# A change to a kernel

A Trainium2 kernel in raw Bass. Each change is traced through the code before it is run; then its result is given, and at the end why.

## The inputs

From the reference program:

~~~python
kernel_name = 'mk_cond_seq_d4_seqx_r4_70ffb0'
~~~

The reference program's inputs, by name, type and shape:

~~~text
x: float32 [8, 512, 256]
cond_1024: float32 [8, 256]
condB_cfgscale: float32 [8]
L0_cond_wi: float32 [256, 256]
L0_cond_ni: float32 [256]
L0_cond_wf: float32 [256, 256]
L0_cond_nf: float32 [256]
L0_cond_wg: float32 [256, 256]
L0_cond_ng: float32 [256]
L0_cond_wo: float32 [256, 256]
L0_cond_no_: float32 [256]
L0_cond_gn: float32 [256]
L0_cond_wm1: float32 [2048, 256]
L0_cond_nm1: float32 [256]
L0_cond_wm2: float32 [256, 1024]
L0_cond_nm2: float32 [1024]
L0_cond_wa0: float32 [256, 256]
L0_cond_na0: float32 [256]
L0_cond_wa1: float32 [1792, 256]
L0_cond_na1: float32 [256]
L0_cond_wa2: float32 [256, 896]
L0_cond_na2: float32 [896]
L0_cond_wa3: float32 [1536, 256]
L0_cond_ba3: float32 [1536]
L0_cond_na3: float32 [256]
L0_cond_wr: float32 [1536]
L0_cond_wa4: float32 [1536, 1536]
L0_cond_ba4: float32 [1536]
L0_cond_na4: float32 [1536]
L1_cond_norm_in_w: float32 [256]
L1_cond_pre_w: float32 [256, 256]
L1_cond_harm_w: float32 [256, 16]
L1_cond_harm_b: float32 [256]
L1_cond_style_w: float32 [256, 256]
L1_cond_merge_w: float32 [256, 512]
L1_cond_merge_b: float32 [256]
L1_cond_ffn_w1: float32 [1024, 256]
L1_cond_ffn_b1: float32 [1024]
L1_cond_ffn_w2: float32 [256, 1024]
L1_cond_ffn_b2: float32 [256]
L1_cond_norm_out_w: float32 [256]
L2_cond_norm1_g: float32 [256]
L2_cond_norm1_b: float32 [256]
L2_cond_Wq: float32 [256, 256]
L2_cond_Wk: float32 [256, 256]
L2_cond_Wv: float32 [256, 256]
L2_cond_Wo: float32 [256, 256]
L2_cond_norm2_g: float32 [256]
L2_cond_norm2_b: float32 [256]
L2_cond_W1: float32 [256, 1024]
L2_cond_W2: float32 [1024, 256]
L2_cond_ada_W: float32 [256, 1536]
L2_cond_ada_b: float32 [1536]
L3_cond_Wm: float32 [256, 1536]
L3_cond_bm: float32 [1536]
L3_cond_Lam_re: float32 [64]
L3_cond_Lam_im: float32 [64]
L3_cond_B_re: float32 [64, 256]
L3_cond_B_im: float32 [64, 256]
L3_cond_C_re: float32 [256, 64]
L3_cond_C_im: float32 [256, 64]
L3_cond_D_diag: float32 [256]
L3_cond_log_step: float32 [64]
L3_cond_Wc: float32 [256, 512]
L3_cond_bc: float32 [512]
L3_cond_W1: float32 [256, 1024]
L3_cond_b1: float32 [1024]
L3_cond_W2: float32 [1024, 256]
L3_cond_b2: float32 [256]
~~~

## The kernel

This version passes the check below. Parts that the changes do not touch are left out, as marked.

~~~python
from contextlib import ExitStack
import concourse.bass as bass
from concourse import mybir
P = 128
ALU = mybir.AluOpType
ACT = mybir.ActivationFunctionType
AX = mybir.AxisListType
F32 = mybir.dt.float32
BF16 = mybir.dt.bfloat16
B, L, D = 8, 512, 256
T = L // P
KD = D // P
FF = 4 * D
KF = FF // P
ADA_H = 64 * ((int(D * 4.0 * 2 / 3) + 255) // 64)
# ... lines 16 to 19 left out
        self.sem = nc.alloc_semaphore(name)
        self.per, self.step, self.primed = per, step, primed
    def at(self, b, n):
        return b * (self.per * self.step) + (n + self.primed) * self.step
class Chain:
    def __init__(self, eng, sem, b=0, per=0):
        self.eng, self.sem, self.b, self.per, self.n = eng, sem, b, per, 0
    def link(self, instruction):
        self.n += 1
        instruction.then_inc(self.sem, 1)
        self.eng.wait_ge(self.sem, self.b * self.per + self.n if self.per else self.n)
# ... lines 31 to 39 left out
        part = self.tile[:, self.used:self.used + n]
# ... lines 41 to 47 left out
def tok(t):
    return slice(t * P, (t + 1) * P)
def tile_of(b, t):
    return bass.ds(b * (T * D) + t * D, D)
def mm(nc, out, pairs, **kw):
    for i, (w, m) in enumerate(pairs):
        last = nc.tensor.matmul(out, w, m, start=(i == 0), stop=(i == len(pairs) - 1), **kw)
    return last
def turn(nc, out, in_, ident):
    return nc.tensor.matmul(out, in_, ident, is_transpose=True, start=True, stop=True)
COND_W = [("wa0", KD, D), ("wa1", KD, 2 * ADA_H), ("wa2", ADA_H // P, D), ("wa3", KD, OUT6), ("wa4", OUT6 // P, OUT6)]
# ... lines 59 to 62 left out
        def sb(name, shape, dt=F32):
            return ctx.enter_context(nc.sbuf_tensor("qw_" + name, shape, dt))
# ... lines 65 to 69 left out
        src, at = [], 0
        for i, (_, k, n, _) in enumerate(groups):
# ... lines 72 to 140 left out
        def sb(name, shape, dt=F32):
            return ctx.enter_context(nc.sbuf_tensor("mb_" + name, shape, dt))
# ... lines 143 to 149 left out
        gate = sb("gate", [B, ADA_H])
        params = sb("params", [B, OUT6])
        xw, junk = sb("xw", [B, OUT6]), sb("junk", [B, OUT6])
        st = sb("st", [B, 5, 8])
# ... lines 154 to 249 left out
def layer0(nc, io, w, mean, ident, passed, mod0, x_res, x_loaded):
    with ExitStack() as ctx:
        def sb(name, shape, dt=F32):
            return ctx.enter_context(nc.sbuf_tensor("l0_" + name, shape, dt))
        def sem(name):
            return nc.alloc_semaphore("l0_" + name)
        def sig(name, per=T, step=1, primed=0):
            return Signal(nc, "l0_" + name, per, step, primed)
        DVE_TILES = (1, 3)
        w_ifg, w_o, w_m1, w_m2 = w["ifg"], w["wo"], w["wm1"], w["wm2"]
# ... lines 260 to 267 left out
        xn, mx, xn2, mx2 = sb("xn", [P, T, D]), sb("mx", [P, T, D]), sb("xn2", [P, T, D]), sb("mx2", [P, T, D])
# ... lines 269 to 278 left out
        add1, add2 = sb("add1", [P, T, D]), sb("add2", [P, T, D])
# ... lines 280 to 287 left out
        psum = ctx.enter_context(nc.psum_tensor("l0_psum", [P, 8, 512], F32))
# ... lines 289 to 298 left out
        xoq_ready, xo_turned, qoT_ready, yo_ready, add1_ready, x1_ready = (
            sig("xoq_ready"), sig("xo_turned"), sig("qoT_ready"), sig("yo_ready"), sig("add1_ready", primed=1), sig("x1_ready"))
        stats2, rstd2_ready, xn2_ready, mx2_ready, ssq2_ready, rms2_ready = (
# ... lines 302 to 305 left out
        hq_ready, h_turned, qhT_ready, y2_ready, add2_ready, x_ready = (
# ... lines 307 to 695 left out
def layer1(nc, io, ident, passed, x_res):
    H2 = io["c_harmonics"].shape[0]
    with ExitStack() as ctx:
        def sb(name, shape, dt=F32):
            return ctx.enter_context(nc.sbuf_tensor("l1_" + name, shape, dt))
        def sem(name):
            return nc.alloc_semaphore("l1_" + name)
        def sig(name, per=T, step=1, primed=0):
            return Signal(nc, "l1_" + name, per, step, primed)
# ... lines 705 to 718 left out
        xn, xb = sb("xn", [P, T, D]), sb("xb", [P, T, D])
# ... lines 720 to 725 left out
        hT, gu = sb("hT", [P, KD, L]), sb("gu", [P, KF, L])
        junk = sb("junk", [P, D])
        psum = ctx.enter_context(nc.psum_tensor("l1_psum", [P, 8, 512], F32))
# ... lines 729 to 731 left out
        ssq_ready, rstd_ready, xn_ready, turned, xT_ready = sig("ssq_ready"), sig("rstd_ready", 1), sig("xn_ready"), sig("turned", KD), sig("xT_ready", KD)
# ... lines 733 to 736 left out
        f1_ready, gu_ready, f2_ready, x_ready, xb_ready = sig("f1_ready", KF), sig("gu_ready", KF), sig("f2_ready"), sig("x_ready", primed=1), sig("xb_ready")
# ... lines 738 to 744 left out
        with nc.Block() as block:
# ... lines 746 to 760 left out
            def pool_stages(stages, b, nxt):
                pool = nc.gpsimd
                for stage, n in stages:
                    if stage in ("norm", "norm2"):
                        squares, counted, sums, root, ready, steps = (
# ... lines 766 to 800 left out
            def act_stages(stages, b, nxt):
                act = nc.scalar
                for stage, n in stages:
# ... lines 804 to 810 left out
                    elif stage in ("turn", "turn2"):
                        source, bank, dst, ready = (turned, 4, xT, xT_ready) if stage == "turn" else (turned2, 2, hT, hT_ready)
# ... lines 813 to 844 left out
            def pe_stages(stages, b, nxt):
                pe = nc.tensor
                for stage, n in stages:
                    if stage in ("turn", "turn2"):
                        source, src, bank, done = (xn_ready, xn, 4, turned) if stage == "turn" else (yn_ready, y, 2, turned2)
# ... lines 850 to 904 left out
            def dve_stages(stages, b, nxt):
                dve = nc.vector
                for stage, n in stages:
# ... lines 908 to 947 left out
                    elif stage == "f2":
                        dve.wait_ge(f2_ready.sem, f2_ready.at(b, n + 1))
                        dve.wait_ge(xb_ready.sem, xb_ready.at(b, n + 1))
                        dve.tensor_tensor(x_res[:, tile_of(b, n)], psum[:, n % 2, 0:D], xb[:, n, :], ALU.add).then_inc(x_ready.sem, 1)
            @block.vector
            def _(dve):
                dve.sem_inc(x_ready.sem, 1)
# ... lines 955 to 982 left out
HEADS, HD = 16, D // 16
SROWS = 6 * HD
MROWS = 3
HGROUP = 4
NG = HEADS // HGROUP
UNITS = HEADS * T
BLOCK = 2 * HD
VSTEP = HD + 1
PRE = 3 * HD
# ... lines 992 to 1065 stand in the diff
            return ctx.enter_context(nc.sbuf_tensor("l2_" + name, shape, dt))
        def sem(name):
            return nc.alloc_semaphore("l2_" + name)
        def sig(name, per=T, step=1):
            return Signal(nc, "l2_" + name, per, step)
        w_qkv, w_o, w_1, w_2 = sb("w_qkv", [P, KD, 3 * D]), sb("w_o", [P, KD, D]), sb("w_1", [P, KD, FF]), sb("w_2", [P, KF, D])
        gate = [sb("gate1", [P, D]), sb("gate2", [P, D])]
# ... lines 1073 to 1076 left out
        half, mx, rd = small(T), small(T, HEADS), small(T, HGROUP)
        cos, sin = sb("cos", [P, T, HD]), sb("sin", [P, T, HD])
        identb = sb("identb", [P, P], BF16)
        qT = [sb(f"qT{i}", [SROWS + MROWS, HEADS, L], BF16) for i in range(2)]
        kT = [sb(f"kT{i}", [SROWS + MROWS, HEADS, L], BF16) for i in range(2)]
        v = [sb(f"v{i}", [P, T, VSTEP * HEADS + BLOCK - VSTEP]) for i in range(2)]
        prob = sb("prob", [P, 2, T, L])
        gu = sb("gu", [P, KF, L])
        early = sb("early", [P, 2, 8, L], BF16)
        part = sb("part", [P, 2, HEADS, 3, HD], BF16)
# ... lines 1087 to 1093 stand in the diff
        flat_gu = gu[:].rearrange("p a b -> p (a b)")
        flat_early = prob[:].rearrange("p a t l -> p (a t l)")
        w_ada = flat_gu[:, 0:KD * OUT6].rearrange("p (k n) -> p k n", k=KD)
# ... lines 1097 to 1100 left out
        loaded, front_loaded, w_o_loaded, mlp_loaded, silu_ready, mod_done, rows_done, rows_ready, rows_stored, mod_ready = (
            sem("loaded"), sem("front_loaded"), sem("w_o_loaded"), sem("mlp_loaded"), sem("silu_ready"), sem("mod_done"), sem("rows_done"),
            sem("rows_ready"), sem("rows_stored"), sem("mod_ready"))
# ... lines 1104 to 1110 stand in the diff
        nm_loaded = sig("nm_loaded", NG * MROWS, 16)
# ... lines 1112 to 1118 stand in the diff
        def bf(a):
            return psum[:, a, :].bitcast(BF16)
        def x_tile(e, t):
            return x_res[:, (e * T + t) * D:(e * T + t + 1) * D]
        def turns():
            for b in range(-1, B + 1):
# ... lines 1125 to 1130 stand in the diff
                pre = "L2_cond_"
                sp.dma_start(condT.rearrange("p (k b) -> p k b", k=KD), io["condT"].rearrange("(k p) b -> p k b", p=P)).then_inc(loaded, 16)
                sp.dma_start(w_ada, io[pre + "ada_W"].rearrange("(k p) n -> p k n", p=P)).then_inc(loaded, 16)
                sp.dma_start(b_ada, io[pre + "ada_b_col"]).then_inc(loaded, 16)
                for i in range(2):
                    sp.dma_start(b_gate[:, i * D:(i + 1) * D], row_of(io[pre + "ada_b"])[:, (3 * i + 2) * D:(3 * i + 3) * D].to_broadcast([B, D])).then_inc(loaded, 16)
                for i, name in enumerate(("norm1_g", "norm1_b", "norm2_g", "norm2_b")):
                    sp.dma_start(norms[:, i, :], io[pre + name + "_col"]).then_inc(loaded, 16)
                for i, name in enumerate(("Wq", "Wk", "Wv")):
# ... lines 1140 to 1142 left out
                sp.dma_start(w_o[:], io[pre + "Wo"].rearrange("(k p) n -> p k n", p=P)).then_inc(w_o_loaded, 16)
                sp.dma_start(w_1[:], io[pre + "W1"].rearrange("(k p) n -> p k n", p=P)).then_inc(mlp_loaded, 16)
                sp.dma_start(w_2[:], io[pre + "W2"].rearrange("(k p) n -> p k n", p=P)).then_inc(mlp_loaded, 16)
# ... lines 1146 to 1148 left out
                for stage, n, e in turns():
                    if stage in ("gate1", "gate2"):
# ... lines 1151 to 1154 left out
                        sp.dma_start(gate[i][:], mod2[e:e + 1, i * D:(i + 1) * D].to_broadcast([P, D])).then_inc(gate_loaded[i].sem, 16)
                    elif stage == "dup":
                        sp.wait_ge(early_ready.sem, early_ready.at(e, T * (n + 1)))
                        if e >= 2:
                            sp.wait_ge(st_ready.sem, st_ready.at(e - 2, UNITS))
                        cols = slice(n * (L // 2), (n + 1) * (L // 2))
                        for i, copies in enumerate((Q_ROWS, K_ROWS)):
                            for to, at, many in copies:
                                for odd in range(2):
                                    sp.dma_start((qT, kT)[i][e % 2][to:to + many, odd:HEADS:2, cols],
                                                 early[odd * PRE + at:odd * PRE + at + many, i, :, cols]).then_inc(dup_loaded.sem, 16)
                    elif stage == "nkeep":
                        sp.wait_ge(nT_ready.sem, nT_ready.at(e, n + 1))
                        for j in range(MROWS):
                            sp.dma_start(qT[e % 2][SROWS + j:SROWS + j + 1, n * HGROUP:(n + 1) * HGROUP, :],
                                         nT[j * HGROUP:(j + 1) * HGROUP, :]).then_inc(nm_loaded.sem, 16)
            @block.gpsimd
            def _(pool):
                nc.gpsimd.memset(half[:], -0.5).then_inc(half_ready, 1)
                nc.gpsimd.tensor_copy(identb[:], ident[:]).then_inc(identb_ready, 1)
                pool.wait_ge(half_ready, 1)
                step = Chain(pool, pool_step)
                for stage, n, e in (("ln1", 0, 0), ("ones", 0, 0), *turns()):
# ... lines 1178 to 1181 left out
                        pool.sem_inc(ones_ready, 1)
                    elif stage in ("ln1", "stats2"):
                        counted, moments, var, root, ready = ((stats, mv1, var1, rstd1, rstd_ready) if stage == "ln1" else (stats2, mv2, var2, rstd2, rstd2_ready))
# ... lines 1185 to 1194 stand in the diff
                nc.scalar.activation(cT.rearrange("p k b -> p (k b)"), condT, ACT.Silu).then_inc(silu_ready, 1)
                for stage, n, e in turns():
                    if stage == "st":
                        s, j = n // HGROUP, n % HGROUP
# ... lines 1199 to 1201 left out
                        elif j == 0 and s == 0:
                            act.wait_ge(mod_ready, 1)
                            act.wait_ge(rows_stored, 16)
                        act.activation(prob[:, s % 2, j, :], psum[:, 2 + n % 2, :], ACT.Exp, scale=float(HD) ** -0.5).then_inc(exp_ready.sem, 1)
                    elif stage == "keep":
# ... lines 1207 to 1209 left out
                        act.activation(ou[:], psum[:, 4, :], ACT.Copy).then_inc(ou_ready.sem, 1)
                    elif stage == "onturn":
                        act.wait_ge(on_turned.sem, on_turned.at(e, n + 1))
                        act.activation(turned_over[:, n, :], psum[:, 6 - n, :], ACT.Copy).then_inc(onT_ready.sem, 1)
# ... lines 1214 to 1217 left out
                    elif stage == "f1":
                        act.wait_ge(f1_ready.sem, f1_ready.at(e, n + 1))
                        act.activation(gu[:, n, :], psum[:, 5 + n % 2, :], ACT.Gelu).then_inc(gu_ready.sem, 1)
                    elif stage == "turn":
                        if e == 0 and n == 0:
                            act.wait_ge(mod_ready, 1)
                        act.wait_ge(turned.sem, turned.at(e, n + 1))
                        act.activation(xT[:, n, :], psum[:, 6 + n, :], ACT.Identity, scale=scale1[:, n, e:e + 1],
                                       bias=shift1[:, n, e:e + 1]).then_inc(xT_ready.sem, 1)
                    elif stage == "qkv":
                        act.wait_ge(qkv_ready.sem, qkv_ready.at(e, n + 1))
                        if n == 0 and e >= 2:
                            act.wait_ge(pv_ready.sem, pv_ready.at(e - 2, NG * T))
                        elif n == 0 and e == 0:
# ... lines 1232 to 1244 stand in the diff
                for j in range(6 * KD):
                    last = mm(nc, psum[:, 0, j * B:(j + 1) * B], [(w_ada[:, k, tok(j)], cT[:, k, :]) for k in range(KD)])
                last.then_inc(mod_done, 1)
                for i in range(2):
                    last = mm(nc, psum[0:B, 1, i * D:(i + 1) * D], [(cT[:, k, :], w_ada[:, k, (3 * i + 2) * D:(3 * i + 3) * D]) for k in range(KD)])
                last.then_inc(rows_done, 1)
                for stage, n, e in turns():
                    if stage == "st":
                        s, j = n // HGROUP, n % HGROUP
# ... lines 1254 to 1257 left out
                        head = s // T * HGROUP + j
                        pe.matmul(psum[:, 2 + n % 2, :], kT[e % 2][:, head, tok(s % T)], qT[e % 2][:, head, :], start=True, stop=True).then_inc(st_ready.sem, 1)
                    elif stage == "pv":
                        g, kt = n // T, n % T
                        pe.wait_ge(exp_ready.sem, exp_ready.at(e, HGROUP * (n + 1)))
                        if kt == 0 and (g or e):
                            pe.wait_ge(ou_ready.sem, ou_ready.at(e, g))
                        for j in range(HGROUP):
                            at = (g * HGROUP + j) * VSTEP
# ... lines 1267 to 1269 left out
                    elif stage == "outurn":
                        pe.wait_ge(ou_ready.sem, ou_ready.at(e, n + 1))
                        if n == 0 and e:
                            pe.wait_ge(gu_ready.sem, gu_ready.at(e - 1, KF))
# ... lines 1274 to 1280 stand in the diff
                            last = turn(nc, psum[:, value_bank(n), tok(t)], ou[:, tok(t)], ident[:])
                        last.then_inc(ou_turned.sem, 1)
                    elif stage == "onturn":
                        pe.wait_ge(on_ready.sem, on_ready.at(e, 2 * (n + 1)))
                        for t in range(T):
                            last = turn(nc, psum[:, 6 - n, tok(t)], tokens[:, t, tok(n)], ident[:])
                        last.then_inc(on_turned.sem, 1)
                    elif stage == "proj":
                        if n == 0:
# ... lines 1290 to 1298 stand in the diff
                        else:
                            pe.wait_ge(hT_ready.sem, hT_ready.at(e, n))
                        for t in range(T):
                            last = turn(nc, psum[:, 5, tok(t)], tokens[:, t, tok(n)], ident[:])
                        last.then_inc(turned2.sem, 1)
                    elif stage == "f1":
# ... lines 1305 to 1308 left out
                        elif n == 1:
                            if e + 2 < B:
                                pe.wait_ge(r_ready.sem, r_ready.at(e + 2, T))
                            pe.wait_ge(on_ready.sem, on_ready.at(e, NG))
                        else:
                            pe.wait_ge(gu_ready.sem, gu_ready.at(e, n - 1))
                        mm(nc, psum[:, 5 + n % 2, :], [(w_1[:, k, tok(n)], turned_over[:, k, :]) for k in range(KD)]).then_inc(f1_ready.sem, 1)
                    elif stage == "f2":
# ... lines 1317 to 1326 stand in the diff
                        if n == 0:
                            pe.wait_ge(xn_ready.sem, xn_ready.at(e, T))
# ... lines 1329 to 1335 stand in the diff
                    elif stage == "qkv":
                        if n == 0:
# ... lines 1338 to 1361 stand in the diff
                            if e:
# ... lines 1363 to 1368 stand in the diff
                                  start=True, stop=True).then_inc(s_ready.sem, 1)
                    elif stage == "nturn":
                        pe.wait_ge(npart_ready.sem, npart_ready.at(e, n + 1))
                        if n or e:
# ... lines 1373 to 1378 stand in the diff
            @block.vector
            def _(dve):
                step = Chain(dve, dve_step)
                def norm(e, bn, moments, counted, before=None):
                    for t in range(T):
                        if before is not None:
                            dve.wait_ge(before.sem, before.at(e, t + 1))
                        last = dve.bn_stats(bn[:, t, :], x_tile(e, t))
# ... lines 1387 to 1389 left out
                def normed(e, dst, moments, root, ready, done):
                    dve.wait_ge(ready.sem, ready.at(e, 1))
                    for t in range(T):
                        dve.tensor_scalar(dst[:, t, :], x_tile(e, t), moments[:, t, 0:1], root[:, t:t + 1], ALU.subtract, ALU.mult).then_inc(done.sem, 1)
# ... lines 1394 to 1408 left out
                dve.sem_inc(mod_ready, 1)
                for stage, n, e in turns():
                    if stage == "s":
                        dve.wait_ge(s_ready.sem, s_ready.at(e, n + 1))
                        dve.tensor_reduce(mx[:, n % T, n // T:n // T + 1], psum[:, n % 2, :], AX.X, ALU.max).then_inc(max_ready.sem, 1)
                    elif stage == "npart":
                        heads = mx[:, :, n * HGROUP:(n + 1) * HGROUP]
                        dve.wait_ge(max_ready.sem, max_ready.at(e, 16 * (n + 1)))
                        if n or e:
                            dve.wait_ge(n_turned.sem, n_turned.at(e, n))
                        step.link(dve.tensor_scalar(npart[:, :, 0, :], heads, -1.0, None, ALU.mult))
                        step.link(dve.scalar_tensor_tensor(out=nres[:, :, 0, :], in0=heads, scalar=-1.0, in1=npart[:, :, 0, :], op0=ALU.mult, op1=ALU.subtract))
                        step.link(dve.tensor_copy(npart[:, :, 1, :], nres[:, :, 0, :]))
                        step.link(dve.tensor_tensor(nres[:, :, 1, :], nres[:, :, 0, :], npart[:, :, 1, :], ALU.subtract))
                        dve.tensor_copy(npart[:, :, 2, :], nres[:, :, 1, :]).then_inc(npart_ready.sem, 1)
                    elif stage == "nkeep":
                        dve.wait_ge(n_turned.sem, n_turned.at(e, n + 1))
                        if n or e:
                            dve.wait_ge(nm_loaded.sem, nm_loaded.at(e, MROWS * n))
                        dve.tensor_copy(nT[:], bf(7)[0:MROWS * HGROUP, 512:1024]).then_inc(nT_ready.sem, 1)
                    elif stage == "divide":
                        dve.wait_ge(ou_turned.sem, ou_turned.at(e, n + 1))
                        heads = psum[:, value_bank(n), :].rearrange("p (t j c) -> p t j c", t=T, j=HGROUP)
                        step.link(dve.reciprocal(rd[:], heads[:, :, :, HD]))
# ... lines 1433 to 1446 stand in the diff
                        normed(e, tokens, mv2, rstd2, rstd2_ready, xn2_ready)
                    elif stage == "end":
# ... lines 1449 to 1463 stand in the diff
                        if n or e:
                            dve.wait_ge(parts_ready.sem, parts_ready.at(e, n))
                        qk = psum[:, 6, :].rearrange("p (h d) -> p h d", d=HD)
                        pairs = psum[:, 6, :].rearrange("p (h d e) -> p h e d", d=HD // 2, e=2)
                        dve.tensor_tensor(rc, qk, cos[:, n:n + 1, :].to_broadcast([P, 2 * HEADS, HD]), ALU.mult)
                        for i in range(2):
                            sin_t = sin[:, n:n + 1, i * HD // 2:(i + 1) * HD // 2].to_broadcast([P, 2 * HEADS, HD // 2])
# ... lines 1471 to 1477 stand in the diff
                            dve.wait_ge(qk_turned.sem, qk_turned.at(e, 2 * n))
                        step.link(dve.tensor_copy(high, rc))
                        step.link(dve.tensor_tensor(rc, rc, high, ALU.subtract))
                        step.link(dve.tensor_copy(low, rc))
                        step.link(dve.tensor_tensor(rc, rc, low, ALU.subtract))
                        dve.tensor_copy(rest, rc).then_inc(parts_ready.sem, 1)
# ... lines 1484 to 1486 left out
DOUBLINGS = L.bit_length() - 1
def layer3(nc, io, ident, passed, x_res, out):
    with ExitStack() as ctx:
        def sb(name, shape, dt=F32):
            return ctx.enter_context(nc.sbuf_tensor("l3_" + name, shape, dt))
        def sem(name):
            return nc.alloc_semaphore("l3_" + name)
        def sig(name, per=T, step=1, primed=0):
            return Signal(nc, "l3_" + name, per, step, primed)
        w_1, w_2, b_1, b_2 = sb("w_1", [P, KD, FF]), sb("w_2", [P, KF, D]), sb("b_1", [P, KF]), sb("b_2", [P, D])
# ... lines 1497 to 1503 left out
        psum = ctx.enter_context(nc.psum_tensor("l3_psum", [P, 8, 512], F32))
        with ExitStack() as s:
# ... lines 1506 to 1524 left out
            with nc.Block() as block:
                @block.sync
                def _(sp):
# ... lines 1528 to 1541 left out
                    for i in range(2):
                        sp.dma_start(b_gate[:, i, :], row_of(io[pre + "bm"])[:, (3 * i + 2) * D:(3 * i + 3) * D].to_broadcast([P, D])).then_inc(loaded, 16)
# ... lines 1544 to 1659 left out
        xn, xT, hn, hT = sb("xn", [P, T, D]), sb("xT", [P, KD, L]), sb("hn", [P, T, D]), sb("hT", [P, KD, L])
        wc, ws, v, cv, sv = sb("wc", [P, L]), sb("ws", [P, L]), sb("v", [P, L]), sb("cv", [P, L]), sb("sv", [P, L])
        add, add2 = sb("add", [P, T, D]), sb("add2", [P, T, D])
        gu = sb("gu", [P, KF, L])
        stats, rstd_ready, xn_ready, turned, xT_ready = sig("stats"), sig("rstd_ready", 1), sig("xn_ready"), sig("turned", KD), sig("xT_ready", KD)
        bu_ready, v_ready, cv_ready, sv_ready = sig("bu_ready", 2), sig("v_ready", 1), sig("cv_ready", 1), sig("sv_ready", 1)
        s5_ready, add1_ready, x1_ready = sig("s5_ready"), sig("add1_ready"), sig("x1_ready")
        stats2, rstd2_ready, xn2_ready, turned2, hT_ready = sig("stats2"), sig("rstd2_ready", 1), sig("xn2_ready"), sig("turned2", KD), sig("hT_ready", KD)
        f1_ready, gu_ready, f2_ready, add2_ready, y_ready, stored = (
# ... lines 1669 to 1675 left out
        with nc.Block() as block:
# ... lines 1677 to 1683 left out
            def pool_stages(stages, b, nxt):
                pool = nc.gpsimd
                for stage, n in stages:
                    if stage in ("norm", "norm2"):
                        counted, ready, steps = (stats, rstd_ready, pool_step) if stage == "norm" else (stats2, rstd2_ready, pool_step2)
# ... lines 1689 to 1716 left out
            def act_stages(stages, b, nxt):
                act = nc.scalar
                for stage, n in stages:
                    if stage in ("turn", "turn2"):
                        source, bank, dst, ready, scale, shift = (
# ... lines 1722 to 1782 left out
            def dve_stages(stages, b, nxt):
                dve = nc.vector
                for stage, n in stages:
                    if stage in ("norm", "norm2"):
                        counted, ready, dst, done, steps = (
# ... lines 1788 to 1829 left out
def build(nc, io, out, layers=(0, 1, 2, 3)):
    with ExitStack() as ctx:
        def sb(name, shape, dt=F32):
            return ctx.enter_context(nc.sbuf_tensor("k_" + name, shape, dt))
# ... lines 1834 to 1838 left out
        if 0 in layers:
            with ExitStack() as l0:
# ... lines 1841 to 1855 left out
                first = len(COND_W)
# ... lines 1857 to 1934 left out
~~~

## The check

Each version is built for the chip and then run in the instruction-level simulator with its race detector on. The run must end, and the outputs must be finite and agree with the reference within bounds. A version can fail by a data race, a semaphore race, a deadlock, NaN or inf, wrong values, a read of memory that it has not written, or a refusal by the build. The simulator fills memory that was never written with NaN and refuses most reads of bytes that still belong to an earlier tile.

## Change 1, to the kernel above

~~~diff
--- before.py
+++ after.py
@@ -992,74 +992,79 @@
 Q_ROWS = ((0, 0, 48), (48, 16, 16), (64, 0, 32))
 K_ROWS = ((0, 0, 32), (32, 16, 16), (48, 0, 48))
 COPIES = 2 * (len(Q_ROWS) + len(K_ROWS))
-BURST = 21
 def attention_order(b):
-    after = [[] for _ in range(UNITS)]
-    def put(slot, *items):
-        after[slot].extend(items)
-    prev, nxt, late = b - 1, b + 1, b + 2
-    now = 0 <= b < B
+    places = []
+    def put(at, *items):
+        places.append((at, len(places), items))
+    prev, old, nxt, late = b - 1, b - 2, b + 1, b + 2
+    now, last = 0 <= b < B, prev == B - 1
+    if now:
+        for n in range(UNITS):
+            put(n, ("st", n, b))
+            if n % HGROUP == 1 and n >= HGROUP:
+                put(n + 0.1, ("pv", n // HGROUP - 1, b))
+    if nxt < B:
+        put(0.3, ("turn", 0, nxt), ("turn", 1, nxt))
     if prev >= 0:
-        put(1, ("pv", NG * T - 1, prev))
-        put(2, ("gate2", 0, prev))
-        put(3, ("keep", NG - 1, prev))
-        put(4, ("outurn", NG - 1, prev))
-        put(5, ("divide", NG - 1, prev))
+        put(1.1, ("pv", NG * T - 1, prev))
+        put(2.1, ("keep", NG - 1, prev))
+        put(3.1, ("outurn", NG - 1, prev), ("divide", NG - 1, prev))
+        put(4.1, ("onturn", 1, prev))
+        put(6.1, ("proj", 0, prev), ("proj", 1, prev), ("mix", 0, prev))
+        put(10.3, ("proj", 2, prev), ("proj", 3, prev), ("mix", 1, prev))
+        put(11.1, ("stats2", 0, prev))
+        put(14.4, ("hn", 0, prev))
+        put(15.5, ("turn2", 0, prev))
+        put(17.5, ("turn2", 1, prev))
+        put(20.5, ("gate2", 0, prev))
+    if now:
+        put(2.2, ("nturn", 2, b))
+        put(3.4, ("nkeep", 2, b))
     if nxt < B:
-        put(0, ("turn", 0, nxt), ("turn", 1, nxt))
-        for t in range(T):
-            put(2 + 4 * t, ("qkv", t, nxt))
-            put(7 + 4 * t, ("qkturn", t, nxt))
-        put(12, ("dup", 0, nxt))
-        put(20, ("dup", 1, nxt))
-    if prev >= 0:
-        put(6, ("onturn", 1, prev))
-        for t in range(T):
-            put(8 + t, ("proj", t, prev), ("mix", t, prev))
-        put(12, ("stats2", 0, prev))
-        put(14, ("hn", 0, prev))
-        put(16, ("turn2", 0, prev))
-        put(17, ("turn2", 1, prev))
+        for t, (qkv, rope, split, qturn, kturn) in enumerate(((3.5, 3.6, 6.2, 8.3, 9.4), (7.5, 7.6, 9.6, 12.3, 13.4),
+                                                              (11.5, 11.6, 14.5, 16.3, 17.4), (15.3, 15.6, 18.3, 19.3, 21.4))):
+            put(qkv, ("qkv", t, nxt))
+            put(rope, ("rope", t, nxt))
+            put(split, ("split", t, nxt))
+            put(qturn, ("qturn", t, nxt))
+            put(kturn, ("kturn", t, nxt))
+        put(13.5, ("dup", 0, nxt))
+        put(21.5, ("dup", 1, nxt))
+    for e, first, at in ((old, 2, (0.4, 2.4, 4.4, 8.5, 12.5, 14.3, 16.5, 18.5)), (prev, 0, (24, 27, 30, 33, 39, 44, 48, 52)), (prev, 2, (60, 61, 62, 63, 64, 65, 66, 67))):
+        if not 0 <= e < B or (first == 2 and (e == B - 1) != (at[0] == 60)):
+            continue
+        for n, where in enumerate(at):
+            put(where + 0.6, ("f2", first * 4 + n, e))
+            if n % 4 == 3:
+                put(where + 0.9, ("end", first + n // 4, e))
     for n in range(KF):
         if prev >= 0:
-            put(BURST, ("f1", n, prev))
+            put(22 + n / 100, ("f1", n, prev))
         if now:
-            put(BURST, ("s", 48 + 2 * n, b), ("s", 49 + 2 * n, b))
+            put(22 + n / 100, ("s", 48 + 2 * n, b), ("s", 49 + 2 * n, b))
     if now:
-        put(BURST, ("npart", NG - 1, b))
-        put(BURST + 2, ("nturn", NG - 1, b))
-        put(BURST + 3, ("nkeep", NG - 1, b))
+        put(22.2, ("npart", NG - 1, b))
+        put(24.3, ("nturn", NG - 1, b))
+        put(25.3, ("nkeep", NG - 1, b))
         for g in range(NG - 1):
-            put(16 * g + 19, ("keep", g, b))
-            put(16 * g + 23, ("outurn", g, b))
-            put(16 * g + 25, ("divide", g, b))
-        put(30, ("gate1", 0, b))
-        put(42, ("onturn", 0, b))
+            put(16 * g + 18.7, ("keep", g, b))
+            put(16 * g + 23.4, ("outurn", g, b))
+            put(16 * g + 24.4, ("divide", g, b))
+        put(30.7, ("gate1", 0, b))
+        put(42.4, ("onturn", 0, b))
     if nxt < B:
         for n in range(48):
-            slot = BURST + 1 + n * 41 // 48
-            put(slot, ("s", n, nxt))
+            at = 22.5 + n * 40 / 48
+            put(at, ("s", n, nxt))
             if n % 16 == 15:
-                put(slot, ("npart", n // 16, nxt))
-                put(min(slot + 2, UNITS - 1), ("nturn", n // 16, nxt))
-                put(min(slot + 3, UNITS - 1), ("nkeep", n // 16, nxt))
-    if prev >= 0:
-        for n in range(4 * T):
-            slot = BURST + 2 + n * 39 // 16
-            put(slot, ("f2", n, prev))
-            if n % 4 == 3:
-                put(slot + 1, ("end", n // 4, prev))
+                put(at, ("npart", n // 16, nxt))
+                if n < 47:
+                    put(at + 2, ("nturn", n // 16, nxt))
+                    put(at + 3, ("nkeep", n // 16, nxt))
     if late < B:
-        put(57, ("ln1", 0, late))
-        put(61, ("xn", 0, late))
-    order = []
-    for i in range(UNITS):
-        if now:
-            order.append(("st", i, b))
-            if i % HGROUP == 1 and i >= HGROUP:
-                order.append(("pv", i // HGROUP - 1, b))
-        order.extend(after[i])
-    return order
+        put(56.8, ("ln1", 0, late))
+        put(60.8, ("xn", 0, late))
+    return [item for _, _, items in sorted(places, key=lambda place: place[:2]) for item in items]
 def layer2(nc, io, ident, nT, mod2, x_res):
     with ExitStack() as ctx:
         def sb(name, shape, dt=F32):
@@ -1087,7 +1092,7 @@
         xn, xT = sb("xn", [P, T, D]), sb("xT", [P, KD, L])
         rc, rs = (xn[:, 2 * i:2 * i + 2, :].rearrange("p a (h d) -> p (a h) d", d=HD) for i in range(2))
         tokens, turned_over = sb("tokens", [P, T, D]), sb("turned_over", [P, KD, L])
-        ou, add = sb("ou", [P, L]), sb("add", [P, 2, D])
+        ou, add1, add2 = sb("ou", [P, L]), sb("add1", [P, 2, D]), sb("add2", [P, D])
         nres = sb("nres", [P, T, 2, HGROUP])
         npart = sb("npart", [P, T, MROWS, HGROUP], BF16)
         psum = ctx.enter_context(nc.psum_tensor("l2_psum", [P, 8, 512], F32))
@@ -1104,7 +1109,7 @@
         half_ready, identb_ready, ones_ready = sem("half_ready"), sem("identb_ready"), sem("ones_ready")
         gate_loaded = [sig("gate1_loaded", 1, 16), sig("gate2_loaded", 1, 16)]
         stats, rstd_ready, xn_ready, turned, xT_ready = sig("stats"), sig("rstd_ready", 1), sig("xn_ready"), sig("turned", KD), sig("xT_ready", KD)
-        qkv_ready, v_ready, r_ready, parts_ready = sig("qkv_ready"), sig("v_ready"), sig("r_ready"), sig("parts_ready")
+        qkv_ready, v_ready, r_ready, roped, parts_ready = sig("qkv_ready"), sig("v_ready"), sig("r_ready"), sig("roped"), sig("parts_ready")
         qk_turned, early_ready, dup_loaded = sig("qk_turned", 2 * T), sig("early_ready", 2 * T), sig("dup_loaded", 2 * COPIES, 16)
         s_ready, max_ready, npart_ready, n_turned, nT_ready = (
             sig("s_ready", UNITS), sig("max_ready", UNITS), sig("npart_ready", NG), sig("n_turned", NG), sig("nT_ready", NG))
@@ -1112,7 +1117,7 @@
         st_ready, exp_ready, pv_ready = sig("st_ready", UNITS), sig("exp_ready", UNITS), sig("pv_ready", NG * T)
         ou_ready, ou_turned, on_ready = sig("ou_ready", NG), sig("ou_turned", NG), sig("on_ready", NG)
         on_turned, onT_ready = sig("on_turned", KD), sig("onT_ready", KD)
-        proj_ready, add1_ready, x1_ready = sig("proj_ready"), sig("add1_ready"), sig("x1_ready")
+        proj_ready, add1_ready, x1_ready = sig("proj_ready"), sig("add1_ready", 2), sig("x1_ready")
         stats2, rstd2_ready, xn2_ready, turned2, hT_ready = sig("stats2"), sig("rstd2_ready", 1), sig("xn2_ready"), sig("turned2", KD), sig("hT_ready", KD)
         f1_ready, gu_ready, f2_ready, add2_ready, x_ready = sig("f1_ready", KF), sig("gu_ready", KF), sig("f2_ready"), sig("add2_ready"), sig("x_ready")
         dve_step, pool_step = sem("dve_step"), sem("pool_step")
@@ -1125,6 +1130,8 @@
                 yield from attention_order(b)
         def value_bank(g):
             return 5 if g == NG - 1 else 6
+        def mlp_bank(e, t):
+            return 5 + t % 2 if e == B - 1 else 5 if t < 2 else 1
         with nc.Block() as block:
             @block.sync
             def _(sp):
@@ -1185,10 +1192,13 @@
                         pool.wait_ge(counted.sem, counted.at(e, T))
                         step.link(pool.tensor_scalar(var[:], moments[:, :, 1], 1.0, 1e-5, ALU.mult, ALU.add))
                         pool.tensor_tensor(root[:], var[:], half[:], ALU.pow).then_inc(ready.sem, 1)
-                    elif stage in ("mix", "end"):
-                        source, ready = (add1_ready, x1_ready) if stage == "mix" else (add2_ready, x_ready)
-                        pool.wait_ge(source.sem, source.at(e, n + 1))
-                        pool.tensor_tensor(x_tile(e, n), x_tile(e, n), add[:, n % 2, :], ALU.add).then_inc(ready.sem, 1)
+                    elif stage == "mix":
+                        pool.wait_ge(add1_ready.sem, add1_ready.at(e, n + 1))
+                        for t in range(2):
+                            pool.tensor_tensor(x_tile(e, 2 * n + t), x_tile(e, 2 * n + t), add1[:, t, :], ALU.add).then_inc(x1_ready.sem, 1)
+                    elif stage == "end":
+                        pool.wait_ge(add2_ready.sem, add2_ready.at(e, n + 1))
+                        pool.tensor_tensor(x_tile(e, n), x_tile(e, n), add2[:], ALU.add).then_inc(x_ready.sem, 1)
             @block.scalar
             def _(act):
                 act.wait_ge(loaded, 16 * 9)
@@ -1232,13 +1242,13 @@
                             act.wait_ge(ones_ready, 1)
                         values = v[e % 2][:, n, 0:HEADS * VSTEP].rearrange("p (h c) -> p h c", c=VSTEP)[:, :, 0:HD]
                         act.activation(values, psum[:, 7, 0:D].rearrange("p (h d) -> p h d", h=HEADS), ACT.Copy).then_inc(v_ready.sem, 1)
-                    elif stage == "qkturn":
+                    elif stage in ("qturn", "kturn"):
+                        i = 0 if stage == "qturn" else 1
                         if n == 0 and e:
                             act.wait_ge(dup_loaded.sem, dup_loaded.at(e, 0))
-                        for i in range(2):
-                            act.wait_ge(qk_turned.sem, qk_turned.at(e, 2 * n + i + 1))
-                            act.activation(early[0:2 * PRE, i, :, tok(n)], bf(i)[0:2 * PRE, :].rearrange("p (h n) -> p h n", h=8),
-                                           ACT.Copy).then_inc(early_ready.sem, 1)
+                        act.wait_ge(qk_turned.sem, qk_turned.at(e, 2 * n + i + 1))
+                        act.activation(early[0:2 * PRE, i, :, tok(n)], bf(0)[0:2 * PRE, :].rearrange("p (h n) -> p h n", h=8),
+                                       ACT.Copy).then_inc(early_ready.sem, 1)
             @block.tensor
             def _(pe):
                 pe.wait_ge(silu_ready, 1)
@@ -1274,7 +1284,7 @@
                         elif n == 0:
                             pe.wait_ge(r_ready.sem, r_ready.at(e + 1, T))
                         elif n == NG - 1 and e:
-                            pe.wait_ge(add2_ready.sem, add2_ready.at(e - 1, T))
+                            pe.wait_ge(add2_ready.sem, add2_ready.at(e - 1, 2))
                         elif n == 2:
                             pe.wait_ge(onT_ready.sem, onT_ready.at(e, 1))
                         for t in range(T):
@@ -1290,9 +1300,9 @@
                             pe.wait_ge(onT_ready.sem, onT_ready.at(e, KD))
                             if e == 0:
                                 pe.wait_ge(w_o_loaded, 16)
-                        if n:
-                            pe.wait_ge(add1_ready.sem, add1_ready.at(e, n))
-                        mm(nc, psum[:, 5, 0:D], [(turned_over[:, k, tok(n)], w_o[:, k, :]) for k in range(KD)]).then_inc(proj_ready.sem, 1)
+                        elif n == 2:
+                            pe.wait_ge(add1_ready.sem, add1_ready.at(e, 1))
+                        mm(nc, psum[:, 5, n % 2 * D:(n % 2 + 1) * D], [(turned_over[:, k, tok(n)], w_o[:, k, :]) for k in range(KD)]).then_inc(proj_ready.sem, 1)
                     elif stage == "turn2":
                         if n == 0:
                             pe.wait_ge(xn2_ready.sem, xn2_ready.at(e, T))
@@ -1317,10 +1327,14 @@
                         t, q = n // 4, n % 4
                         if n == 0:
                             pe.wait_ge(gu_ready.sem, gu_ready.at(e, KF))
-                        if q == 0 and t:
+                        elif q == 0 and e == B - 1:
+                            pe.wait_ge(add2_ready.sem, add2_ready.at(e, t - 1))
+                        elif q == 0 and t == 2:
+                            pe.wait_ge(max_ready.sem, max_ready.at(min(e + 2, B - 1), 48 if e + 2 < B else UNITS))
+                        elif q == 0:
                             pe.wait_ge(add2_ready.sem, add2_ready.at(e, t))
                         for f in (2 * q, 2 * q + 1):
-                            last = pe.matmul(psum[:, 5, 0:D], gu[:, f, tok(t)], w_2[:, f, :], start=(f == 0), stop=(f == KF - 1))
+                            last = pe.matmul(psum[:, mlp_bank(e, t), 0:D], gu[:, f, tok(t)], w_2[:, f, :], start=(f == 0), stop=(f == KF - 1))
                         if q == 3:
                             last.then_inc(f2_ready.sem, 1)
                     elif stage == "turn":
@@ -1329,7 +1343,7 @@
                             if e >= 2:
                                 pe.wait_ge(on_ready.sem, on_ready.at(e - 2, NG - 1))
                         elif e:
-                            pe.wait_ge(nT_ready.sem, nT_ready.at(e - 1, NG - 1))
+                            pe.wait_ge(nT_ready.sem, nT_ready.at(e - 1, NG - 2))
                         for t in range(T):
                             last = turn(nc, psum[:, 6 + n, tok(t)], xn[:, t, tok(n)], ident[:])
                         last.then_inc(turned.sem, 1)
@@ -1338,24 +1352,29 @@
                             pe.wait_ge(xT_ready.sem, xT_ready.at(e, KD))
                             if e == 0:
                                 pe.wait_ge(front_loaded, 16 * 5)
+                            else:
+                                pe.wait_ge(nT_ready.sem, nT_ready.at(e - 1, NG - 1))
                         else:
                             pe.wait_ge(r_ready.sem, r_ready.at(e, n))
                             pe.wait_ge(v_ready.sem, v_ready.at(e, n))
                         mm(nc, psum[:, 6, :], [(xT[:, k, tok(n)], w_qkv[:, k, 0:2 * D]) for k in range(KD)])
                         mm(nc, psum[:, 7, 0:D], [(xT[:, k, tok(n)], w_qkv[:, k, 2 * D:3 * D]) for k in range(KD)]).then_inc(qkv_ready.sem, 1)
-                    elif stage == "qkturn":
-                        pe.wait_ge(parts_ready.sem, parts_ready.at(e, n + 1))
-                        if n == 0 and e:
-                            pe.wait_ge(max_ready.sem, max_ready.at(e - 1, 48))
-                        elif n == 0:
-                            pe.wait_ge(identb_ready, 1)
-                            pe.wait_ge(mod_ready, 1)
-                        for i in range(2):
+                    elif stage in ("qturn", "kturn"):
+                        i = 0 if stage == "qturn" else 1
+                        if i:
+                            pe.wait_ge(early_ready.sem, early_ready.at(e, 2 * n + 1))
+                        else:
+                            pe.wait_ge(parts_ready.sem, parts_ready.at(e, n + 1))
                             if n:
-                                pe.wait_ge(early_ready.sem, early_ready.at(e, 2 * (n - 1) + i + 1))
-                            for h in range(HEADS // 2):
-                                last = turn(nc, bf(i)[0:2 * PRE, tok(h)], part[:, i, 2 * h:2 * h + 2, :, :].rearrange("p h a d -> p (h a d)"), identb[:])
-                            last.then_inc(qk_turned.sem, 1)
+                                pe.wait_ge(early_ready.sem, early_ready.at(e, 2 * n))
+                            elif e:
+                                pe.wait_ge(max_ready.sem, max_ready.at(e - 1, 48))
+                            else:
+                                pe.wait_ge(identb_ready, 1)
+                                pe.wait_ge(mod_ready, 1)
+                        for h in range(HEADS // 2):
+                            last = turn(nc, bf(0)[0:2 * PRE, tok(h)], part[:, i, 2 * h:2 * h + 2, :, :].rearrange("p h a d -> p (h a d)"), identb[:])
+                        last.then_inc(qk_turned.sem, 1)
                     elif stage == "s":
                         if n == 0:
                             pe.wait_ge(dup_loaded.sem, dup_loaded.at(e, 2 * COPIES))
@@ -1363,6 +1382,8 @@
                                 pe.wait_ge(max_ready.sem, max_ready.at(e - 1, UNITS))
                         elif n == 48:
                             pe.wait_ge(early_ready.sem, early_ready.at(min(e + 1, B - 1), 2 * T))
+                            if e >= 2:
+                                pe.wait_ge(add2_ready.sem, add2_ready.at(e - 2, T))
                         if n >= 2:
                             pe.wait_ge(max_ready.sem, max_ready.at(e, n - 1))
                         pe.matmul(psum[:, n % 2, :], qT[e % 2][0:SROWS, n // T, tok(n % T)], kT[e % 2][0:SROWS, n // T, :],
@@ -1373,6 +1394,8 @@
                             pe.wait_ge(nT_ready.sem, nT_ready.at(e, n))
                         front = e + 1 if n == NG - 1 else e
                         pe.wait_ge(v_ready.sem, v_ready.at(min(front, B - 1), T))
+                        if n == 2 and e + 1 < B:
+                            pe.wait_ge(xT_ready.sem, xT_ready.at(e + 1, KD))
                         for t in range(T):
                             last = turn(nc, bf(7)[0:MROWS * HGROUP, 512 + t * P:512 + (t + 1) * P], npart[:, t, :, :].rearrange("p a h -> p (a h)"), identb[:])
                         last.then_inc(n_turned.sem, 1)
@@ -1433,14 +1456,13 @@
                         dve.tensor_tensor(tokens[:, :, n * HGROUP * HD:(n + 1) * HGROUP * HD].rearrange("p t (j d) -> p t j d", j=HGROUP), heads[:, :, :, 0:HD],
                                           rd[:].rearrange("p t (j a) -> p t j a", a=1).to_broadcast([P, T, HGROUP, HD]), ALU.mult).then_inc(on_ready.sem, 1)
                     elif stage == "mix":
-                        dve.wait_ge(proj_ready.sem, proj_ready.at(e, n + 1))
+                        dve.wait_ge(proj_ready.sem, proj_ready.at(e, 2 * n + 2))
                         if n == 0:
                             dve.wait_ge(gate_loaded[0].sem, gate_loaded[0].at(e, 1))
-                        if n >= 2:
-                            dve.wait_ge(x1_ready.sem, x1_ready.at(e, n - 1))
-                        elif e:
-                            dve.wait_ge(x_ready.sem, x_ready.at(e - 1, n + 3))
-                        dve.tensor_tensor(add[:, n % 2, :], psum[:, 5, 0:D], gate[0][:], ALU.mult).then_inc(add1_ready.sem, 1)
+                        if n or e:
+                            dve.wait_ge(x1_ready.sem, x1_ready.at(e, 2 * n))
+                        dve.tensor_tensor(add1[:], psum[:, 5, :].rearrange("p (a d) -> p a d", a=2),
+                                          gate[0][:].rearrange("p (a d) -> p a d", a=1).to_broadcast([P, 2, D]), ALU.mult).then_inc(add1_ready.sem, 1)
                     elif stage == "stats2":
                         norm(e, bn2, mv2, stats2, x1_ready)
                     elif stage == "hn":
@@ -1449,15 +1471,15 @@
                         dve.wait_ge(f2_ready.sem, f2_ready.at(e, n + 1))
                         if n == 0:
                             dve.wait_ge(gate_loaded[1].sem, gate_loaded[1].at(e, 1))
-                        if n >= 2:
-                            dve.wait_ge(x_ready.sem, x_ready.at(e, n - 1))
-                        dve.tensor_tensor(add[:, n % 2, :], psum[:, 5, 0:D], gate[1][:], ALU.mult).then_inc(add2_ready.sem, 1)
+                        if n or e:
+                            dve.wait_ge(x_ready.sem, x_ready.at(e, n))
+                        dve.tensor_tensor(add2[:], psum[:, mlp_bank(e, n), 0:D], gate[1][:], ALU.mult).then_inc(add2_ready.sem, 1)
                     elif stage == "ln1":
                         norm(e, bn1, mv1, stats)
                     elif stage == "xn":
                         dve.wait_ge(parts_ready.sem, parts_ready.at(e, 0))
                         normed(e, xn, mv1, rstd1, rstd_ready, xn_ready)
-                    elif stage == "qkv":
+                    elif stage == "rope":
                         if e == 0 and n == 0:
                             dve.wait_ge(front_loaded, 16 * 5)
                         dve.wait_ge(qkv_ready.sem, qkv_ready.at(e, n + 1))
@@ -1471,7 +1493,9 @@
                             last = dve.tensor_tensor(rs[:, :, i * HD // 2:(i + 1) * HD // 2], pairs[:, :, 1 - i, :], sin_t, ALU.mult)
                         last.then_inc(r_ready.sem, 1)
                         dve.wait_ge(r_ready.sem, r_ready.at(e, n + 1))
-                        step.link(dve.tensor_tensor(rc, rc, rs, ALU.add))
+                        dve.tensor_tensor(rc, rc, rs, ALU.add).then_inc(roped.sem, 1)
+                    elif stage == "split":
+                        dve.wait_ge(roped.sem, roped.at(e, n + 1))
                         parts = part[:].rearrange("p i h a d -> p (i h) a d")
                         low, high, rest = parts[:, :, 0, :], parts[:, :, 1, :], parts[:, :, 2, :]
                         if n or e:
~~~

### Trace

1. Inventory, in diff order.
   - `attention_order`: slots become sorted real-valued places; `f2`/`end` for t=2,3 of batch b-2 move into block b; `nturn 2`/`nkeep 2` move into the next block; `qkturn` becomes `qturn`/`kturn`; DVE `qkv` becomes `rope`/`split`.
   - Buffers: `add` becomes `add1` [P,2,D] and `add2` [P,D].
   - Signals: `roped` is new and `add1_ready` has per=2.
   - `mlp_bank`: banks 5 and 1, or 5 and 6 for the last batch.
   - Pool `mix`/`end`; ACT turns read bank 0.
   - PE waits change in `outurn`, `proj`, `f2`, `turn`, `qkv`, `qturn`/`kturn`, `s`, `nturn`; DVE `mix`/`end`/`rope`/`split` change.

2. Order of the halves of `f2`. For e<7, t=0,1 run in block e+1 at 24.6 to 52.6, and t=2,3 in block e+2 at 1.0 to 19.1. For e=7, the `(prev, 2, (60, ...))` entry supplies t=2,3 in block 8. The test `(e == B - 1) != (at[0] == 60)` skips exactly the duplicate. Counts stay monotone: e's `end` 2,3 precede e+1's `end` 0.

3. Bank 1 in `f2`. At t=2 PE waits for `max_ready.at(min(e + 2, B - 1), 48 ...)`. In block 5 (e=3) that covers s 0..47 of batch 5, the last readers. At t=3 it waits for `add2_ready.at(e, 3)`. The next `s 48` waits for `add2_ready.at(e - 2, T)`. Block 8 uses UNITS. Closed. `gu` is rewritten only after `f1_ready`, and those f1 matmuls follow the old f2 on PE, whose matmuls complete in order by the Trainium skill's TensorE page.

4. Bank 5. `outurn 3` of e waits for `add2_ready.at(e - 1, 2)`, the readers of t=0,1. `proj 0` waits for `onT_ready`, and `proj 2` for `add1_ready.at(e, 1)`, which is 2e+1 and reached by mix 0. Do proj 0 and 1 sharing a bank break accumulation? Group 0 is finished when group 1 clears the written-bits, and only bits are cleared, so the data stays. The last batch alternates 5 and 6 and waits for `add2_ready.at(e, t - 1)`, which frees the bank used two tiles earlier.

5. `add1` and `add2`. Mix n waits for `x1_ready.at(e, 2 * n)`, and Pool adds two counts per mix. End n waits for `x_ready.at(e, n)`, so the single buffer is free. The broadcast gate has shape [P,2,D] against bank 5's 512 columns, with one PSUM input. Legal. The waits of `gate1` on SP are left out, so whether they use `add1_ready` cannot be told.

6. Rope and split. The add into `rc` increments `roped`; split waits for `roped.at(e, n + 1)`; rope n waits for `parts_ready.at(e, n)`. Split 1 (9.6) waits for `qk_turned.at(e, 2)`, given by kturn 0 at 9.4; split 3 (18.3) for kturn 2 at 17.4. No cycle. `qturn` waits for `early_ready` 2n when n>0 (for n=0 for `max_ready.at(e - 1, 48)`, or for `mod_ready` in batch 0), and `kturn` for 2n+1, so bank 0 is drained each time.

7. Bank 7. Turn 1 of e waits for `nT_ready.at(e - 1, 2)`. Then `nturn 2` waits for `xT_ready.at(e + 1, KD)`, and `qkv 0` waits for `nT_ready.at(e - 1, 3)`, nkeep 2 at 3.4 before 3.5. Closed on visible lines. The `st` waits on `nm_loaded` are left out; group 2 is first needed at st 32.

8. Bank 6 through `outurn`. `value_bank` gives 6 for g=0,1,2. The waits are: n=0, `gu_ready.at(e - 1, KF)` or `r_ready`; n=3, `add2_ready`; n=2, `onT_ready.at(e, 1)`. For n=1 only `ou_ready.at(e, 2)` stands, an ACT count. Who keeps outurn 1 behind DVE's divide 0, which reads bank 6?

9. Middle block, b=3: divide 0 is at 24.4 on DVE. The `s` matmuls of batch 4 run from 22.5 to 61.67, each from n=2 on with `max_ready.at(e, n - 1)`. Those around place 35 need reductions that DVE issues after divide 0, and DVE is strict FIFO. PE therefore knows divide 0 is past before outurn 1 at 16+23.4 = 39.4. Closed for b<7.

10. Last compute block, b=7: nxt=8 is not below B, so no `s` is emitted after place 22. What else ties PE to DVE between 24.4 and 39.4?
    - `st` 25..39: the drain of banks 2/3 is by exp on ACT; the `nm_loaded` wait is left out, and group 3's rows are needed only at st 48.
    - `pv`: `exp_ready` and `ou_ready`, ACT.
    - f2 n=0 of e=6 (24.6): `gu_ready`, ACT. Places 27.6, 30.6 and 33.6 have no wait.
    - f2 n=4: `add2_ready.at(6, 1)`, which DVE increments in end 0 (33.9), after divide 0. Its place is 39+0.6 = 39.6, after outurn 1 at 39.4.
    - nturn 3 stands at 24.3, before divide 0.

11. Before the change, f2 n=4 stood at 23 + 4*39//16 = 32, and outurn 1 at 39. Its `add2_ready.at(e, 1)` came from end 0 at slot 31, after divide 0 at 25. That wait carried the edge in block 7, and the new order moves it behind the write it had guarded.

12. Could ACT carry it? `ou_ready.at(7, 2)` comes from keep 1, whose waits are left out; the printed lines show the `ou` buffer released by `ou_turned`, a PE count. Exp and Gelu show only PE inputs. No printed line joins divide 0 to outurn 1, so `turn(nc, psum[:, value_bank(n), tok(t)], ...)` on bank 6 for e=7, n=1 is unordered with `reciprocal(rd[:], heads[:, :, :, HD])` and the multiply that read bank 6. Same bank and partitions: by the Trainium skill's PSUM page such an overlap between TensorE and VectorE is a collision.

13. Outurn 2 of e=7 is held by `onT_ready.at(e, 1)`, which follows `on_ready` 2, so only g=1 is exposed. Weighing: values would probably come right by timing, the counts show no cycle, and no unwritten read appeared. The forecast is an unordered write against a read on PSUM bank 6 in the last batch; the reservation is a left-out wait in `st` or `keep` that would tie in DVE.

Verdict before the run: it fails with a data race (chance of passing: 21 in 100).

### Result

The version failed with a data race.

~~~text
PsumBankConflict: PSUM bank conflict (core 0): PE WRITE(l2_psum) and the earlier DVE READ(l2_psum) both use PSUM bank 6, partitions 0-31, and nothing orders them: the earlier instruction is DVE instruction #2528 and engine PE is only synchronized with DVE instructions through #2526.
Prior Instruction I-13858 : DVE TensorTensor wait:S[l2_dve_step]>=305 out=[dt.float32@l2_tokens_set:[[1024, 128], [256, 4], [1, 64]]] in=[dt.float32@l2_psum_set+3072:[[4096, 128], [32, 16], [1, 16]], dt.float32@l2_small_set+212:[[320, 128], [1, 16], [0, 16]]] op=AluOpType.mult  update:S[l2_on_ready]++1
Current Instruction I-11088 :  PE Matmult wait:S[l2_ou_ready]>=30 out=[dt.float32@l2_psum_set+3072:[[4096, 128], [1, 128]]] in=[dt.float32@k_ident_set:[[128, 128], [1, 128]], dt.float32@l2_ou_set:[[512, 128], [1, 128]]] start_tensor_calc=True stop_tensor_calc=True is_transpose=True tile_size=(128, 128) tile_position=(0, 0) 
~~~

## Trying a fix

Steps 10 to 12 found it: PE's `l2_ou_ready` >= 30 is `ou_ready.at(7, 2)`, outurn 1, and DVE #2528 is divide 0's multiply, beyond PE's #2526. A repair must give outurn 1 divide 0's count, `on_ready.at(e, 1)`; waiting there does not depend on stage places.

~~~diff
--- before.py
+++ after.py
@@ -1286,4 +1286,6 @@
                         elif n == NG - 1 and e:
                             pe.wait_ge(add2_ready.sem, add2_ready.at(e - 1, 2))
+                        elif n == 1:
+                            pe.wait_ge(on_ready.sem, on_ready.at(e, 1))
                         elif n == 2:
                             pe.wait_ge(onT_ready.sem, onT_ready.at(e, 1))
~~~

Divide 0 increments `on_ready` with its last read of bank 6, so `on_ready.at(e, 1)` orders both reads before outurn 1. Divide 0 needs only outurn 0 and stands at 24.4 against 39.4, so no cycle appears; divide 1 counts only after outurn 1. Outurns 2 and 3 keep their own guards. The remaining risk is a second fault in block 8 or in a left-out wait that this stop hid. Chance of passing: 86 in 100.

The patched version failed with a data race.

~~~text
RaceCondition: Single-core race (core 0)
WRITE(l2_small) without proper synchronization with prior op READ(l2_small) which is DVE instruction #2535, but this WRITE is only synchronized with DVE instructions through #2534.
Prior Instruction I-13884 : DVE TensorTensor wait:S[l2_dve_step]>=307 out=[dt.float32@l2_tokens_set+128:[[1024, 128], [256, 4], [1, 64]]] in=[dt.float32@l2_psum_set+3072:[[4096, 128], [32, 16], [1, 16]], dt.float32@l2_small_set+212:[[320, 128], [1, 16], [0, 16]]] op=AluOpType.mult  update:S[l2_on_ready]++1
Current Instruction I-13886 : DVE Reciprocal wait:S[l2_ou_turned]>=32 out=[dt.float32@l2_small_set+212:[[320, 128], [1, 16]]] in=[dt.float32@l2_psum_set+2576:[[4096, 128], [32, 16]]]  update:S[l2_dve_step]++1
~~~

### A second try, on top of the first

The bank 6 fault is gone; a second one it hid now shows, inside DVE. The current reciprocal waits for `l2_ou_turned` >= 32, which is `ou_turned.at(7, 4)`: divide 3 of batch 7 overwrites `rd`. DVE #2535, writing tokens from +128, is divide 2's multiply, still reading `rd`. Formerly outurn 3 waited for `add2_ready.at(e - 1, T)`, whose end 3 stood at slot 60, after divide 2 at 57. The change asks only for count 2, reached by end 1 at 52.9, before divide 2 at 56.4; block 7 has no later `s` or `ln1` work to supply the order. Bank 5 needs only that count 2, so a repair belongs at `rd`: each divide waits for the previous multiply's `on_ready.at(e, n)`, covering every reuse.

~~~diff
--- before.py
+++ after.py
@@ -1453,4 +1453,6 @@
                         dve.tensor_copy(nT[:], bf(7)[0:MROWS * HGROUP, 512:1024]).then_inc(nT_ready.sem, 1)
                     elif stage == "divide":
+                        if n or e:
+                            dve.wait_ge(on_ready.sem, on_ready.at(e, n))
                         dve.wait_ge(ou_turned.sem, ou_turned.at(e, n + 1))
                         heads = psum[:, value_bank(n), :].rearrange("p (t j c) -> p t j c", t=T, j=HGROUP)
~~~

`on_ready.at(e, n)` is exactly the number of multiplies issued before this divide, all earlier in DVE's own queue, so the wait ends and every read of `rd` precedes the next reciprocal. The next increment comes after the wait, so no semaphore race follows, and no buffer grows. The remaining risk lies later in block 8, where mix, `stats2`, `hn` and the last ends run; their printed waits appear complete. Chance of passing: 87 in 100.

The patched version passed the check.

The pass confirms both waits together; the patched version was not run on a chip, and no run tested the second hunk alone. Both missing orders are supplied and the whole change is kept; that a chip would meet the second hazard is not shown. Where other waits already order the divides, the second wait adds nothing new. "A repair must give outurn 1 divide 0's count" is too strict: a wait for a later DVE count, such as the `add2_ready` count that did it before the change, would order the write too. "Still reading `rd`" goes too far: the message shows missing order.

## Why change 1 failed

Both rules follow from the messages: a PSUM bank that another engine has read, or a buffer such as `rd`, may be rewritten by a later instruction only once something, such as a wait, direct or through a chain of waits, orders its last read before the write, and for `rd` issue order on DVE alone does not satisfy the check. By the Trainium skill's PSUM page, TensorE and VectorE overlapping on one bank and quadrant raise `PSUM_COLLISION`, and colliding reads mostly return wrong data, so on a chip the first could give wrong results.

The trace in hindsight. The forecast was right about the first fault, and steps 10 and 11 decided it. The trace missed the second: step 4 took the lower `add2_ready` count in `outurn` 3 as enough for bank 5, which it is, but did not ask what else the old count ordered; `rd` was examined in no step.

Step 12 is false where it says "the printed lines show the `ou` buffer released by `ou_turned`". The only printed wait on `ou_turned` is DVE's in `divide`; ACT's waits in `keep` are left out, so that part was a guess. Step 5 left open the SP waits that are not printed, and steps 7, 10 and 13 left-out `st` or `keep` waits. The first result settles those of step 13: no left-out wait orders `divide` 0 before this write.

To carry over. When stages with waits are moved in an interleaved schedule, or a wait's count is lowered, check in every batch, above all in the last, where other stages drop out, whether a reused PSUM bank or scratch buffer was ordered only by that wait of an unrelated stage.
